# A change to a kernel

A Trainium2 kernel in Tile for eight cores. Each change is traced through the code before it is run; then its result is given, and at the end why.

## The reference

~~~python
import numpy as np
import jax
import jax.numpy as jnp
def _softmax(x, axis=-1):
    return jax.nn.softmax(x, axis=axis)
def _gelu(x):
    return jax.nn.gelu(x, approximate=True)
def _silu(x):
    return jax.nn.silu(x)
def _sigmoid(x):
    return jax.nn.sigmoid(x)
def _layernorm(x, axis=-1, eps=1e-05):
    m = jnp.mean(x, axis=axis, keepdims=True)
    v = jnp.var(x, axis=axis, keepdims=True)
    return (x - m) / jnp.sqrt(v + eps)
def _scatter_add(tgt, idx, src, axis=0):
    return tgt.at[idx].add(src)
def _segment_sum(src, seg, n):
    return jax.ops.segment_sum(src, seg, n)
kernel_name = 'mk_sandwich_d1_jaxref_r8_2ba04a'
def setup_float32(seed: int=0):
    np.random.seed(seed)
    _w = jnp.asarray
    def _L0_attn_setup():
        import jax, jax.numpy as jnp
        import numpy as np
        DIM = 512
        N_HEADS = 32
        N_KV_HEADS = 8
        HEAD_DIM = DIM // N_HEADS
        N_REP = N_HEADS // N_KV_HEADS
        THETA = 10000.0
        B, S = (4, 128)
        def _rope_cos_sin(seq_len):
            freqs = 1.0 / THETA ** (jnp.arange(0, HEAD_DIM, 2, dtype=jnp.float32) / HEAD_DIM)
            t = jnp.arange(seq_len, dtype=jnp.float32)
            ang = jnp.outer(t, freqs)
            return (jnp.cos(ang), jnp.sin(ang))
        def _apply_rope(x, cos, sin):
            xr = x[..., 0::2]
            xi = x[..., 1::2]
            c = cos[None, :, None, :]
            s = sin[None, :, None, :]
            out_r = xr * c - xi * s
            out_i = xr * s + xi * c
            return jnp.stack([out_r, out_i], axis=-1).reshape(x.shape)
        key = jax.random.key(0)
        ks = jax.random.split(key, 5)
        sc = 1.0 / np.sqrt(DIM).astype(np.float32)
        x = jax.random.normal(ks[0], (B, S, DIM), jnp.float32)
        wq = jax.random.normal(ks[1], (DIM, N_HEADS * HEAD_DIM), jnp.float32) * sc
        wk = jax.random.normal(ks[2], (DIM, N_KV_HEADS * HEAD_DIM), jnp.float32) * sc
        wv = jax.random.normal(ks[3], (DIM, N_KV_HEADS * HEAD_DIM), jnp.float32) * sc
        wo = jax.random.normal(ks[4], (N_HEADS * HEAD_DIM, DIM), jnp.float32) * sc
        return {'x': x, 'wq': wq, 'wk': wk, 'wv': wv, 'wo': wo}
    _L0_attn_in = _L0_attn_setup()
    def _L0_ffn_setup():
        import jax, jax.numpy as jnp
        import numpy as np
        BATCH, TOK, DIM, OUT = (4, 256, 512, 512)
        E, R, TOP_K = (8, 16, 2)
        SCALING = 16.0 / R
        key = jax.random.key(0)
        ks = jax.random.split(key, 6)
        return {'x': jax.random.normal(ks[0], (BATCH, TOK, DIM), dtype=jnp.float32), 'W_base': jax.random.normal(ks[1], (OUT, DIM), dtype=jnp.float32) / np.sqrt(DIM), 'b_base': jax.random.normal(ks[2], (OUT,), dtype=jnp.float32) * 0.01, 'W_gate': jax.random.normal(ks[3], (E, DIM), dtype=jnp.float32) * 0.01, 'A': jax.random.normal(ks[4], (E, R, DIM), dtype=jnp.float32) / np.sqrt(DIM), 'B': jax.random.normal(ks[5], (OUT, OUT // OUT * R * 0 + R), dtype=jnp.float32)[None].repeat(E, 0) * 0.0 + jax.random.normal(ks[5], (E, OUT, R), dtype=jnp.float32) * 0.02}
    _L0_ffn_in = _L0_ffn_setup()
    _d = {'L0_attn_x': _L0_attn_in['x'], 'L0_attn_wq': _L0_attn_in['wq'], 'L0_attn_wk': _L0_attn_in['wk'], 'L0_attn_wv': _L0_attn_in['wv'], 'L0_attn_wo': _L0_attn_in['wo'], 'L0_ffn_W_base': _L0_ffn_in['W_base'], 'L0_ffn_b_base': _L0_ffn_in['b_base'], 'L0_ffn_W_gate': _L0_ffn_in['W_gate'], 'L0_ffn_A': _L0_ffn_in['A'], 'L0_ffn_B': _L0_ffn_in['B']}
    _x0 = _d['L0_attn_x']
    _d['L0_attn_x'] = jax.random.normal(jax.random.fold_in(jax.random.key(0), 1), (4, 256, 512), dtype=_x0.dtype)
    del _x0
    return _d
def reference_float32(L0_attn_x, L0_attn_wq, L0_attn_wk, L0_attn_wv, L0_attn_wo, L0_ffn_W_base, L0_ffn_b_base, L0_ffn_W_gate, L0_ffn_A, L0_ffn_B):
    def _L0_attn_ref(x, wq, wk, wv, wo):
        import jax, jax.numpy as jnp
        import numpy as np
        DIM = 512
        N_HEADS = 32
        N_KV_HEADS = 8
        HEAD_DIM = DIM // N_HEADS
        N_REP = N_HEADS // N_KV_HEADS
        THETA = 10000.0
        B, S = (4, 128)
        def _rope_cos_sin(seq_len):
            freqs = 1.0 / THETA ** (jnp.arange(0, HEAD_DIM, 2, dtype=jnp.float32) / HEAD_DIM)
            t = jnp.arange(seq_len, dtype=jnp.float32)
            ang = jnp.outer(t, freqs)
            return (jnp.cos(ang), jnp.sin(ang))
        def _apply_rope(x, cos, sin):
            xr = x[..., 0::2]
            xi = x[..., 1::2]
            c = cos[None, :, None, :]
            s = sin[None, :, None, :]
            out_r = xr * c - xi * s
            out_i = xr * s + xi * c
            return jnp.stack([out_r, out_i], axis=-1).reshape(x.shape)
        bsz, seq_len, _ = x.shape
        q = (x @ wq).reshape(bsz, seq_len, N_HEADS, HEAD_DIM)
        k = (x @ wk).reshape(bsz, seq_len, N_KV_HEADS, HEAD_DIM)
        v = (x @ wv).reshape(bsz, seq_len, N_KV_HEADS, HEAD_DIM)
        cos, sin = _rope_cos_sin(seq_len)
        q = _apply_rope(q, cos, sin)
        k = _apply_rope(k, cos, sin)
        k = jnp.repeat(k, N_REP, axis=2)
        v = jnp.repeat(v, N_REP, axis=2)
        scores = jnp.einsum('bqhd,bkhd->bhqk', q, k) / np.float32(np.sqrt(HEAD_DIM))
        mask = jnp.triu(jnp.full((seq_len, seq_len), -jnp.inf, dtype=scores.dtype), k=1)
        scores = scores + mask
        attn = jax.nn.softmax(scores.astype(jnp.float32), axis=-1).astype(q.dtype)
        out = jnp.einsum('bhqk,bkhd->bqhd', attn, v).reshape(bsz, seq_len, N_HEADS * HEAD_DIM)
        return out @ wo
    def _L0_ffn_ref(x, W_base, b_base, W_gate, A, B):
        import jax, jax.numpy as jnp
        import numpy as np
        BATCH, TOK, DIM, OUT = (4, 256, 512, 512)
        E, R, TOP_K = (8, 16, 2)
        SCALING = 16.0 / R
        result = jnp.einsum('bnd,od->bno', x, W_base) + b_base
        logits = jnp.einsum('bnd,ed->bne', x, W_gate)
        probs = jax.nn.softmax(logits.astype(jnp.float32), axis=-1)
        top_p, top_i = jax.lax.top_k(probs, TOP_K)
        top_p = top_p / jnp.sum(top_p, axis=-1, keepdims=True)
        top_p = top_p.astype(x.dtype)
        route_w = jnp.sum(jax.nn.one_hot(top_i, E, dtype=x.dtype) * top_p[..., None], axis=-2)
        h = jnp.einsum('bnd,erd->bner', x, A)
        hw = h * route_w[..., None]
        delta = jnp.einsum('bner,eor->bno', hw, B)
        return result + delta * SCALING
    x = L0_attn_x
    x = x + _layernorm(_L0_attn_ref(_layernorm(x, axis=-1), L0_attn_wq, L0_attn_wk, L0_attn_wv, L0_attn_wo), axis=-1)
    x = x + _layernorm(_L0_ffn_ref(_layernorm(x, axis=-1), L0_ffn_W_base, L0_ffn_b_base, L0_ffn_W_gate, L0_ffn_A, L0_ffn_B), axis=-1)
    return x
_drawn_inputs = setup_float32
def setup_float32(seed=0):
    import zlib
    import numpy as np
    out = dict(_drawn_inputs(seed))
    spreads = {}
    factors = {'L0_ffn_b_base': 8.0}
    for name, (base, spread) in spreads.items():
        noise = np.random.default_rng([zlib.crc32(name.encode()), seed]).standard_normal(out[name].shape)
        drawn = base * np.exp(spread * noise) if base else spread * noise
        out[name] = jnp.asarray(drawn.astype(out[name].dtype))
    for name, factor in factors.items():
        out[name] = (out[name] * factor).astype(out[name].dtype)
    return out
def setup_inputs():
    return {k: jnp.asarray(v).astype(jnp.bfloat16) for k, v in setup_float32(0).items()}
def reference(**inputs):
    out = reference_float32(**{k: v.astype(jnp.float32) for k, v in inputs.items()})
    return jax.tree.map(lambda v: v.astype(jnp.bfloat16), out)
~~~

## The kernel

This version passes the check below. Lines that stand in the diff are not repeated here, as marked.

~~~python
# ... lines 1 to 3 stand in the diff
from concourse import mybir
from concourse.libnrt import PhysicalAddress, get_dma_mask_from_physical, logical_to_physical_core_id
BF = mybir.dt.bfloat16
F32 = mybir.dt.float32
ALU = mybir.AluOpType
ACT = mybir.ActivationFunctionType
AX = mybir.AxisListType
EPS = 1e-5
NEG = -1e30
P = 128
def input_shard_spec():
    return {"L0_attn_x": (("core_a", "core_b"), None, None)}
def _rope_np():
    freqs = 1.0 / 10000.0 ** (np.arange(0, 16, 2, dtype=np.float32) / 16)
    ang = np.outer(np.arange(256, dtype=np.float32), freqs)
    return np.cos(ang), np.sin(ang)
def _tables():
    cos, sin = _rope_np()
    d = np.arange(P) % 16
    C = cos[:, d // 2].T
    S = sin[:, d // 2].T
    perm = np.zeros((P, 2, 2, P), np.float32)
    for g in range(2):
        for j in range(4):
            for u in range(2):
                for e in range(16):
                    row = 16 * (4 * g + j)
                    col = 32 * j + 16 * u + e
                    perm[row + e, g, 0, col] = 1.0
                    perm[row + (e ^ 1), g, 1, col] = -1.0 if e % 2 == 0 else 1.0
    shared = np.concatenate([C, S, perm.reshape(P, 512)], axis=1)
    sg = np.where(d % 2 == 0, -1.0, 1.0)[:, None]
    per = []
    for h in range(2):
        toks = 2 * np.arange(P) + h
        half = (np.arange(P) % 32) // 16
        csq = np.where(half[:, None] == 0, C[:, toks], sg * S[:, toks])
        key = np.arange(P)[:, None]
        mA = (key <= toks[None, :64]).astype(np.float32)
        mB = (key + 128 <= toks[None, 64:]).astype(np.float32)
        mq = np.where(np.arange(256)[None, :] <= toks[:, None], 0.0, NEG)
        per.append(np.concatenate([csq, mA, mB, mq], axis=1))
    bf = ml_dtypes.bfloat16
    return shared.astype(bf), np.concatenate(per, axis=0).astype(bf)
def kernel(tc, ins, outs):
    nc = tc.nc
    x, out = ins["L0_attn_x"], outs[0]
# ... lines 51 to 63 stand in the diff
            return bank()[:].bitcast(BF)
        nc.scalar.preload_act_table_set("natural_log_exp_and_others")
        xt = sb("xt", [P, 2, 512], BF)
        wq = sb("wq", [P, 4, 512], BF)
        wqs = ins["L0_attn_wq"][:, :].rearrange("(p k) n -> p k n", k=4)
        wk = sb("wk", [P, 4, 128], BF)
        wv = sb("wv", [P, 4, 128], BF)
        tab = sb("tab", [P, 1024], BF)
        ptab = sb("ptab", [P, 256], BF)
        nc.sync.dma_start(out=xt[:, 0, :], in_=x[0, 0:128, :])
        nc.scalar.dma_start(out=xt[:, 1, :], in_=x[0, 128:256, :])
        nc.sync.dma_start(out=wq[:, 0:2, :], in_=wqs[:, 0:2, :])
        nc.scalar.dma_start(out=wq[:, 2:4, :], in_=wqs[:, 2:4, :])
        nc.scalar.dma_start(out=wk[:], in_=ins["L0_attn_wk"][:, :].rearrange("(p k) n -> p k n", k=4))
        hs = nc.sync.partition_id() % 2
        ha = nc.scalar.partition_id() % 2
        nc.sync.dma_start(out=ptab[:], in_=per_d[bass.ds(hs * 128, 128), 0:256])
        nc.sync.dma_start(out=tab[:], in_=sh_d[:, :])
        perm = tab[:, 512:1024].rearrange("p (g v c) -> p g v c", g=2, v=2)
        csq, mA, mB = ptab[:, 0:128], ptab[:, 128:192], ptab[:, 192:256]
        wo = sb("wo", [P, 4, 512], BF)
        nc.sync.dma_start(out=wo[:], in_=ins["L0_attn_wo"][:, :].rearrange("(c p) n -> p c n", p=P))
        nc.sync.dma_start(out=wv[:], in_=ins["L0_attn_wv"][:, :].rearrange("(p k) n -> p k n", k=4))
        xw = sb("xw", [P, 512], BF)
        nc.sync.dma_start(out=xw[:], in_=x[0].rearrange("(p two) n -> p two n", two=2)[:, bass.ds(hs, 1), :])
        wb = sb("wb", [P, 4, 512], BF)
        nc.sync.dma_start(out=wb[:], in_=ins["L0_ffn_W_base"][:, :].rearrange("(k p) n -> p k n", p=P))
        aa = sb("aa", [P, 512], BF)
        nc.sync.dma_start(out=aa[:], in_=ins["L0_ffn_A"][:, :, :].rearrange("e r d -> (e r) d"))
        wg = sb("wg", [8, 512], BF)
        nc.sync.dma_start(out=wg[:], in_=ins["L0_ffn_W_gate"][:, :])
        bl = sb("bl", [P, 4, 8, 16], BF)
        for k in range(4):
            nc.sync.dma_start(out=bl[:, k, :, :], in_=ins["L0_ffn_B"][:, :, :].rearrange("e (k p) r -> k p e r", p=P)[k])
        bb = sb("bb", [P, 512], BF)
        nc.sync.dma_start(out=bb[:], in_=ins["L0_ffn_b_base"][:].unsqueeze(0).to_broadcast([P, 512]))
        wz = sb("wz", [P, 512], BF)
        nc.vector.memset(wz[:], 0.0)
        epst = sb("epst", [P, 1])
        nc.vector.memset(epst[:], EPS)
        ones = sb("ones", [P, 2], BF)
        nc.vector.memset(ones[:, 0:1], 1.0)
        nc.vector.memset(ones[:, 1:2], -1.0 / 512)
        ev = [sb(f"ev{r}", [P, 512], BF) for r in range(1, 8)]
        for e in ev:
            nc.vector.memset(e[:], 0.0)
        def dummies(n, m=512):
            t = bank()
            for _ in range(n):
                nc.tensor.matmul(t[:, 0:m], lhsT=wz[:, 0:128], rhs=wz[:, 0:m], start=True, stop=True)
        dummies(9)
        ident = sb("ident", [P, P], BF)
        nc.gpsimd.memset(ident[:], 0.0)
        nc.gpsimd.affine_select(out=ident[:], in_=ident[:], compare_op=ALU.not_equal, fill=1.0, base=0, pattern=[[-1, P]], channel_multiplier=1)
        tie = sb("tie", [P, 136], BF)
        nc.gpsimd.iota(tie[:, 128:136], pattern=[[-1, 8]], base=7, channel_multiplier=0, allow_small_or_imprecise_dtypes=True)
        nc.gpsimd.memset(tie[:, 0:128], 0.0)
        nc.gpsimd.tensor_scalar(out=tie[:], in0=tie[:], scalar1=2.0 ** -16, scalar2=0.0, op0=ALU.mult, op1=ALU.add)
        v1 = sb("v1", [P, 2, 8, 17], BF)
        nc.gpsimd.memset(v1[:, :, :, 16:17], 1.0)
        pB = sb("pB", [P, 4, 8, 128], BF)
        nc.gpsimd.memset(pB[:, :, :, 0:64], 0.0)
        with tc.collective(replica_groups=[list(range(8))], shared_outs=[e[:] for e in ev], sems=7) as cc:
            wqr = sb("wqr", [P, 4, 4, 8, 2, 16], BF)
            def qsrc(k):
                return wq[:, k, :].rearrange("p (a r d) -> p r a d", a=8, r=4)
            def plain(eng, k):
                eng.tensor_copy(out=wqr[:, k, :, :, 0, :], in_=qsrc(k))
# ... lines 132 to 139 stand in the diff
            rs1 = [sb(f"rs1{t}", [P, 1]) for t in range(2)]
            xn = sb("xn", [P, 2, 512], BF)
            xv = xn[:].rearrange("p t (d k) -> p t k d", k=4)
            xnT = sb("xnT", [P, 4, 256], BF)
            xqT = sb("xqT", [P, 4, 128], BF)
            def stats(t):
                st = sb(f"st{t}", [P, 6])
                nc.vector.bn_stats(st[:], xt[:, t, :])
                nc.vector.bn_aggr(mv1[t][:], st[:])
                ln = sb(f"ln1{t}", [P, 1])
                nc.scalar.activation(out=ln[:], in_=mv1[t][:, 1:2], func=ACT.Ln, bias=epst[:], scale=1.0)
                nc.scalar.activation(out=rs1[t][:], in_=ln[:], func=ACT.Exp, scale=-0.5)
            def normx(t):
                nc.vector.tensor_scalar(out=xn[:, t, :], in0=xt[:, t, :], scalar1=mv1[t][:, 0:1], scalar2=rs1[t][:], op0=ALU.subtract, op1=ALU.mult)
            def tr(t):
                psb = bankb()[:, 0:512].rearrange("p (k n) -> p k n", k=4)
                for k in range(4):
# ... lines 157 to 252 stand in the diff
            def wmean():
                t = bank()
                for dc in range(4):
                    for oc in range(4):
                        nc.tensor.matmul(t[:, dc:dc + 1], lhsT=wb[:, oc, 128 * dc:128 * dc + 128], rhs=ones[:, 1:2], start=(oc == 0), stop=(oc == 3))
# ... lines 258 to 265 stand in the diff
                return psb
            def wTe(dc, psb, act=False):
                if act:
                    nc.scalar.activation(out=wbc[:, dc, :], in_=psb, func=ACT.Identity, bias=wmu[:, dc:dc + 1], scale=1.0)
                else:
                    nc.vector.tensor_scalar(out=wbc[:, dc, :], in0=psb, scalar1=wmu[:, dc:dc + 1], scalar2=None, op0=ALU.add)
            def agx():
                psb = bankb()[:, 0:544].rearrange("p (k n) -> p k n", k=4)
                for dc in range(4):
                    nc.tensor.transpose(psb[:, dc, 0:128], aa[:, 128 * dc:128 * dc + 128], ident[:])
                    nc.tensor.transpose(psb[:, dc, 128:136], wg[:, 128 * dc:128 * dc + 128], ident[0:8, 0:8])
                nc.vector.tensor_copy(out=agT[:], in_=psb)
            woc = sb("woc", [P, 4, 512], BF)
            cur, w = wo[:].rearrange("p (a b) n -> p a b n", b=2)[:, :, 1, :], 256
            while w >= 1:
                nxt = sb(f"wos{w}", [P, 2, w])
                nc.gpsimd.tensor_tensor(out=nxt[:], in0=cur[:, :, 0:w], in1=cur[:, :, w:2 * w], op=ALU.add)
                cur, w = nxt, w // 2
            nc.gpsimd.tensor_scalar(out=wom[:].rearrange("p (a b) -> p a b", b=2)[:, :, 1], in0=cur[:, :, 0], scalar1=-1.0 / 512, scalar2=0.0, op0=ALU.mult, op1=ALU.add)
            for c in (0, 2, 1, 3):
                nc.gpsimd.tensor_scalar(out=woc[:, c, :], in0=wo[:, c, :], scalar1=wom[:, c:c + 1], scalar2=1.0, op0=ALU.add, op1=ALU.mult)
            bsum = sb("bsum", [P, 1])
            bc = sb("bc", [P, 512], BF)
            def bias():
                bj = sb("bj", [P, 512], BF)
                nc.vector.tensor_scalar(out=bj[:], in0=bb[:], scalar1=-1.0 / 512, scalar2=0.0, op0=ALU.mult, op1=ALU.add, accum_out=bsum[:])
                nc.gpsimd.tensor_scalar(out=bc[:], in0=bb[:], scalar1=bsum[:], scalar2=1.0, op0=ALU.add, op1=ALU.mult)
            mvo = sb("mvo", [P, 2])
            xc = sb("xc", [P, 512])
            def own():
                sto = sb("sto", [P, 6])
# ... lines 297 to 346 stand in the diff
                c = sb("fl_c", [P, 32], BF)
                nc.gpsimd.tensor_tensor(out=c[:], in0=a[:], in1=b[:], op=ALU.mult)
                return c
            def sq_rstd(src, name, scale=1.0, bias=0.0):
                junk = sb(name + "_junk", [P, 512], BF)
                ss = sb(name + "_ss", [P, 1])
                nc.scalar.activation(out=junk[:], in_=src, func=ACT.Square, scale=scale, accum_out=ss[:])
                ln = sb(name + "_l", [P, 1])
                nc.scalar.activation(out=ln[:], in_=ss[:], func=ACT.Ln, bias=epst[:], scale=1.0 / 512)
                rs = sb(name + "_r", [P, 1])
                nc.scalar.activation(out=rs[:], in_=ln[:], func=ACT.Exp, scale=-0.5, bias=bias)
# ... lines 358 to 398 stand in the diff
                nb = sb(tag + "nb", [P, 1])
                nc.vector.tensor_scalar(out=nb[:], in0=m8[:, 0:1], scalar1=r2[:], scalar2=-1.0, op0=ALU.mult, op1=ALU.mult)
# ... lines 401 to 407 stand in the diff
                nc.vector.reciprocal(es[:], es[:])
                hw = sb(tag + "hw", [P, 8, 16], BF)
                nc.vector.scalar_tensor_tensor(out=hw[:], in0=ph[:, 0:128].rearrange("p (e r) -> p e r", e=8), scalar=es[:], in1=em[:].unsqueeze(2).to_broadcast([P, 8, 16]), op0=ALU.mult, op1=ALU.mult)
                for k in range(4):
                    nc.tensor.matmul(pr, lhsT=uT[:, k, :], rhs=wbc[:, k, :], start=(k == 0), stop=False)
                nc.tensor.matmul(pr, lhsT=ds[:], rhs=bc[:], start=False, stop=False)
                psb = bankb()
                nc.tensor.transpose(psb[:, 0:128], hw[:].rearrange("p e r -> p (e r)"), ident[:])
                hT = sb(tag + "hT", [P, 128], BF)
                nc.vector.tensor_copy(out=hT[:], in_=psb[:, 0:128])
                nc.tensor.matmul(pr, lhsT=hT[:], rhs=wbc[:, 4, :], start=False, stop=True)
                if prep:
                    fc = safe_flag()
                    pf = bank()
                    nc.tensor.matmul(pf[0:1, 0:32], lhsT=ones[:, 0:1], rhs=fc[:], start=True, stop=True)
                    with nc.allow_low_precision(reason="counts up to 4096"):
                        nc.vector.tensor_reduce(out=flag[:], in_=pf[0:1, 0:32], op=ALU.add, axis=AX.X)
                _, r3 = sq_rstd(pr, tag + "n3", scale=r2[:], bias=b2[:])
                nc.vector.scalar_tensor_tensor(out=mine[:], in0=pr, scalar=r3[:], in1=x1[:], op0=ALU.mult, op1=ALU.add)
            tail("", True)
            good = nc.values_load(flag[0:1, 0:1], min_val=0, max_val=32 * P)
# ... lines 429 to 441 stand in the diff
                            nc.vector.tensor_reduce(out=mx[:], in_=sm[:], op=ALU.max, axis=AX.X)
                            nc.vector.tensor_scalar(out=mx[:], in0=mx[:], scalar1=-0.25, scalar2=None, op0=ALU.mult)
                            pq = sb("f_pq", [P, 256], BF)
                            den = sb("f_den", [P, 1])
                            nc.scalar.activation(out=pq[:], in_=sm[:], func=ACT.Exp, scale=0.25, bias=mx[:], accum_out=den[:])
                            psb = bankb()[:, 0:256]
                            for c in range(2):
# ... lines 449 to 460 stand in the diff
                eng.dma_start(out=ob[r // 2, r % 2], in_=src[:])
            store(nc.sync, 0, mine)
            for arm in tc.SwitchCoreId([mybir.EngineType.Pool], n=256):
                rank = arm.logical % 8
                phys = [logical_to_physical_core_id(arm.logical - rank + r, arm.node_id_4, trn_type="TRN2") for r in range(8)]
                masks = [get_dma_mask_from_physical(q, phys[0]) for q in phys]
                if rank:
                    pa = PhysicalAddress.from_phys(phys[0])
                    cc.remote_dma(ev[rank - 1][:], mine[:], remote_sem=cc.sems[rank - 1], pid=pa.pnc, routing_id=pa.rid, dma_engine_mask=masks[rank])
                else:
                    cc.wait_entry_barrier(synchronizes=[e[:] for e in ev])
                    for r in range(1, 8):
                        cc.wait_inc(cc.sems[r - 1], bin(masks[r]).count("1"), acquire=[ev[r - 1][:]])
        for n, r in enumerate((1, 2, 4, 3, 6, 5, 7)):
            store(nc.scalar if n % 2 == 0 else nc.sync, r, ev[r - 1])
~~~

## The check

Each version is built for the chip and then run in the instruction-level simulator with its race detector on. The run must end, and the outputs must be finite and agree with the reference within bounds. A version can fail by a data race, a semaphore race, a deadlock, NaN or inf, wrong values, a read of memory that it has not written, or a refusal by the build. The simulator fills memory that was never written with NaN and refuses most reads of bytes that still belong to an earlier tile. Tile gives a tile its slot at its first write; tiles of one tag take their slots in the order in which the code first writes them, while other ready work may be reordered; a deadlock over slots is found when the kernel is built.

## Change 1, to the kernel above

~~~diff
--- before.py
+++ after.py
@@ -1,3 +1,4 @@
+from contextlib import ExitStack
 import numpy as np
 import ml_dtypes
 import concourse.bass as bass
@@ -51,13 +52,17 @@
     sh_np, per_np = _tables()
     sh_d = nc.inline_tensor(sh_np, name="tab_shared")
     per_d = nc.inline_tensor(per_np, name="tab_per")
-    with tc.sbuf_pool(name="w", bufs=1) as wp, tc.psum_pool(name="pp", bufs=2) as pp, \
-            tc.psum_pool(name="po", bufs=1) as op_, tc.psum_pool(name="pm", bufs=2) as pm, \
-            tc.manual_schedule():
+    with tc.sbuf_pool(name="w", bufs=1) as wp, tc.psum_pool(name="po", bufs=1) as op_, \
+            tc.psum_pool(name="pm", bufs=2) as pm, ExitStack() as stack, tc.manual_schedule():
+        pools = {}
+        def psum(name, shape):
+            if "now" in pools:
+                pools.pop("now").close()
+            pools["now"] = stack.enter_context(ExitStack())
+            pool = pools["now"].enter_context(tc.psum_pool(name=name, bufs=4 * 512 // shape[1], reuse_waits="tile"))
+            return lambda: pool.tile(shape, F32, name=name)
         def sb(name, shape, dt=F32):
             return wp.tile(shape, dt, name=name)
-        def pair():
-            return pp.tile([P, 1024], F32, name="pair")
         def bank():
             return pm.tile([P, 512], F32, name="bank")
         def bankb():
@@ -132,8 +137,8 @@
             def swap(cp, k, b):
                 cp(out=wqr[:, k, :, :, 1, :].rearrange("p r a (i b) -> p r a i b", b=2)[:, :, :, :, b],
                    in_=qsrc(k).rearrange("p r a (i b) -> p r a i b", b=2)[:, :, :, :, 1 - b])
-            plain(nc.gpsimd, 0)
-            plain(nc.gpsimd, 1)
+            for k in range(4):
+                plain(nc.gpsimd, k)
             sc = nc.scalar.copy
             vc = nc.vector.tensor_copy
             mv1 = [sb(f"mv1{t}", [P, 2]) for t in range(2)]
@@ -157,96 +162,95 @@
                     nc.tensor.transpose(psb[:, k, :], xv[:, t, k, :], ident[:])
                 nc.vector.tensor_copy(out=xnT[:, :, 128 * t:128 * (t + 1)], in_=psb)
                 nc.scalar.copy(out=xqT[:, :, 64 * t:64 * t + 64].unsqueeze(3), in_=psb.rearrange("p k (i two) -> p k i two", two=2)[:, :, :, bass.ds(ha, 1)])
+            early = psum("pe", [P, 512])
             stats(0)
             swap(sc, 0, 0)
             stats(1)
             normx(0)
-            plain(nc.vector, 2)
             normx(1)
             swap(sc, 0, 1)
             swap(sc, 1, 0)
             tr(0)
-            plain(nc.vector, 3)
+            tr(1)
             swap(sc, 1, 1)
-            tr(1)
             dummies(2)
             swap(vc, 3, 0)
             swap(vc, 3, 1)
+            swap(vc, 2, 1)
             swap(sc, 2, 0)
-            swap(sc, 2, 1)
-            kp = pair()
+            kp, kq = early(), [early(), early()]
             for k in range(4):
                 nc.tensor.matmul(kp[:, 0:256], lhsT=wk[:, k, :], rhs=xnT[:, k, :], start=(k == 0), stop=(k == 3))
             kCS = sb("kCS", [P, 2, 256], BF)
             nc.vector.tensor_tensor(out=kCS[:], in0=kp[:, 0:256].unsqueeze(1).to_broadcast([P, 2, 256]), in1=tab[:, 0:512].rearrange("p (v n) -> p v n", v=2), op=ALU.mult)
             q32 = sb("q32", [P, 2, 4, 128], BF)
-            k32 = sb("k32", [P, 2, 256], BF)
-            qp = pair()
-            def qproj(g):
-                dst = qp[:, 512 * g:512 * g + 512].rearrange("p (r q) -> p r q", r=4)
-                for r in range(4):
+            k32 = [sb(f"k32{g}", [P, 256], BF) for g in range(2)]
+            qp = [early(), bank()]
+            def qproj(g, rs):
+                for r in rs:
                     for k in range(4):
-                        nc.tensor.matmul(dst[:, r, :], lhsT=wqr[:, k, r, 4 * g:4 * g + 4].rearrange("p j v d -> p (j v d)"), rhs=xqT[:, k, :], start=(k == 0), stop=(k == 3))
-                nc.vector.tensor_tensor(out=q32[:, g, :, :], in0=dst, in1=csq.unsqueeze(1).to_broadcast([P, 4, 128]), op=ALU.mult)
-            qproj(0)
+                        nc.tensor.matmul(qp[g][:, 128 * r:128 * r + 128], lhsT=wqr[:, k, r, 4 * g:4 * g + 4].rearrange("p j v d -> p (j v d)"), rhs=xqT[:, k, :], start=(k == 0), stop=(k == 3))
+            def qrope(g):
+                nc.vector.tensor_tensor(out=q32[:, g, :, :], in0=qp[g][:].rearrange("p (r q) -> p r q", r=4), in1=csq.unsqueeze(1).to_broadcast([P, 4, 128]), op=ALU.mult)
+            qproj(0, range(4))
             for g in range(2):
-                o = kp[:, 512 + 256 * g:768 + 256 * g]
-                nc.tensor.matmul(o, lhsT=perm[:, g, 0, :], rhs=kCS[:, 0, :], start=True, stop=False)
-                nc.tensor.matmul(o, lhsT=perm[:, g, 1, :], rhs=kCS[:, 1, :], start=False, stop=True)
-            nc.scalar.copy(out=k32[:], in_=kp[:, 512:1024].rearrange("p (g n) -> p g n", g=2))
+                nc.tensor.matmul(kq[g][:, 0:256], lhsT=perm[:, g, 0, :], rhs=kCS[:, 0, :], start=True, stop=False)
+                nc.tensor.matmul(kq[g][:, 0:256], lhsT=perm[:, g, 1, :], rhs=kCS[:, 1, :], start=False, stop=True)
+                nc.scalar.copy(out=k32[g][:], in_=kq[g][:, 0:256])
+            qrope(0)
             wom = sb("wom", [P, 4])
-            for c in (0, 2):
+            def womean(c):
                 wj = sb(f"wj{c}", [P, 512], BF)
                 nc.vector.tensor_scalar(out=wj[:], in0=wo[:, c, :], scalar1=-1.0 / 512, scalar2=0.0, op0=ALU.mult, op1=ALU.add, accum_out=wom[:, c:c + 1])
-            qproj(1)
-            po = op_.tile([P, 1024], F32, name="po")
-            pog = po[:].rearrange("p (g n) -> p g n", g=2)
+            womean(0)
+            womean(2)
+            po = [op_.tile([P, 4, 4, 17], F32, name=f"po{g}") for g in range(2)]
             pA = sb("pA", [P, 4, 8, 128], BF)
             on = sb("on", [P, 2, 2, 128], BF)
             oT = sb("oT", [P, 4, 128], BF)
-            rda = sb("rda", [P, 2, 2, 8])
+            rda = sb("rda", [P, 2, 16])
+            def rows(j):
+                return slice(32 * j, 32 * j + 32)
             def sA(i, g):
                 t = pair()
                 for jj in range(2):
-                    js = slice(64 * i + 32 * jj, 64 * i + 32 * jj + 32)
-                    nc.tensor.matmul(t[:, 512 * jj:512 * jj + 512], lhsT=k32[js, g, 0:128], rhs=q32[js, g, :, :], start=True, stop=True)
+                    js = rows(2 * i + jj)
+                    nc.tensor.matmul(t[:, 512 * jj:512 * jj + 512], lhsT=k32[g][js, 0:128], rhs=q32[js, g, :, :], start=True, stop=True)
                 return t
-            def sB(i):
+            def sB(i, g):
                 t = pair()
-                for g in range(2):
-                    for jj in range(2):
-                        js = slice(64 * i + 32 * jj, 64 * i + 32 * jj + 32)
-                        nc.tensor.matmul(t[:, 512 * jj + 256 * g:512 * jj + 256 * g + 256], lhsT=k32[js, g, 128:256], rhs=q32[js, g, :, 64:128], start=True, stop=True)
+                for jj in range(2):
+                    js = rows(2 * i + jj)
+                    nc.tensor.matmul(t[:, 512 * jj:512 * jj + 256], lhsT=k32[g][js, 128:256], rhs=q32[js, g, :, 64:128], start=True, stop=True)
                 return t
-            def eA(i, g, t, jjs=(0, 2)):
-                n = jjs[1] - jjs[0]
-                dst = pA[:, 2 * i + jjs[0]:2 * i + jjs[1], 4 * g:4 * g + 4, :]
-                nc.scalar.activation(out=dst, in_=t[:, 512 * jjs[0]:512 * jjs[1]].rearrange("p (j r q) -> p j r q", q=128, r=4), func=ACT.Exp, scale=0.25)
-                sl = dst[:, :, :, 0:64]
-                nc.vector.tensor_tensor(out=sl, in0=sl, in1=mA.unsqueeze(1).unsqueeze(1).to_broadcast([P, n, 4, 64]), op=ALU.mult)
-            def eB(i, t):
-                dst = pB[:, 2 * i:2 * i + 2, :, 64:128].rearrange("p j h q -> p (j h) q")
-                nc.scalar.activation(out=dst, in_=t[:].rearrange("p (h q) -> p h q", q=64), func=ACT.Exp, scale=0.25)
-                nc.vector.tensor_tensor(out=dst, in0=dst, in1=mB.unsqueeze(1).to_broadcast([P, 16, 64]), op=ALU.mult)
-            def av(j, gs=(0, 1)):
-                for g in gs:
+            def eA(i, g, t):
+                dst = pA[:, 2 * i:2 * i + 2, 4 * g:4 * g + 4, :]
+                nc.scalar.activation(out=dst, in_=t[:].rearrange("p (j r q) -> p j r q", q=128, r=4), func=ACT.Exp, scale=0.25)
+            def mskA(i, g):
+                sl = pA[:, 2 * i:2 * i + 2, 4 * g:4 * g + 4, 0:64]
+                nc.vector.tensor_tensor(out=sl, in0=sl, in1=mA.unsqueeze(1).unsqueeze(1).to_broadcast([P, 2, 4, 64]), op=ALU.mult)
+            def eB(i, g, t):
+                dst = pB[:, 2 * i:2 * i + 2, 4 * g:4 * g + 4, 64:128]
+                nc.scalar.activation(out=dst, in_=t[:].rearrange("p (j n) -> p j n", j=2)[:, :, 0:256].rearrange("p j (r q) -> p j r q", q=64), func=ACT.Exp, scale=0.25)
+            def mskB(i, g):
+                sl = pB[:, 2 * i:2 * i + 2, 4 * g:4 * g + 4, 64:128]
+                nc.vector.tensor_tensor(out=sl, in0=sl, in1=mB.unsqueeze(1).unsqueeze(1).to_broadcast([P, 2, 4, 64]), op=ALU.mult)
+            def av(i, g, src, c):
+                for j in (2 * i, 2 * i + 1):
                     for r in range(4):
-                        o = pog[:, g, 17 * (4 * j + r):17 * (4 * j + r) + 17]
-                        nc.tensor.matmul(o, lhsT=pA[:, j, 4 * g + r, :], rhs=v1[:, 0, 4 * g + j, :], start=True, stop=False, skip_group_check=True)
-                        nc.tensor.matmul(o, lhsT=pB[:, j, 4 * g + r, :], rhs=v1[:, 1, 4 * g + j, :], start=False, stop=True, skip_group_check=True)
-            def flip(i, gs=(0, 1)):
-                psb = bankb()[:, 0:256].rearrange("p (g q) -> p g q", g=2)
-                for g in gs:
-                    nc.tensor.transpose(psb[:, g, :], on[:, g, i, :], ident[:])
-                sl = slice(gs[0], gs[-1] + 1)
-                nc.vector.tensor_copy(out=oT[:].rearrange("p (g i) q -> p g i q", g=2)[:, sl, i, :], in_=psb[:, sl, :])
-            def norm(i, gs=(0, 1)):
-                sl, n = slice(gs[0], gs[-1] + 1), len(gs)
-                src = pog[:, sl, 136 * i:136 * i + 136].rearrange("p g (h e) -> p g h e", e=17)
-                rd = rda[:, i, sl, :].unsqueeze(3)
-                nc.vector.reciprocal(rd, src[:, :, :, 16:17])
-                nc.vector.tensor_tensor(out=on[:, sl, i, :].rearrange("p g (h e) -> p g h e", e=16), in0=src[:, :, :, 0:16], in1=rd.to_broadcast([P, n, 8, 16]), op=ALU.mult)
-                flip(i, gs)
+                        nc.tensor.matmul(po[g][:, j, r, :], lhsT=src[:, j, 4 * g + r, :], rhs=v1[:, c, 4 * g + j, :], start=(c == 0), stop=(c == 1), skip_group_check=True)
+            def flip(g, iis):
+                psb = bankb()[:, 0:256].rearrange("p (i q) -> p i q", i=2)
+                for i in iis:
+                    nc.tensor.transpose(psb[:, i, :], on[:, g, i, :], ident[:])
+                sl = slice(iis[0], iis[-1] + 1)
+                nc.vector.tensor_copy(out=oT[:, 2 * g + iis[0]:2 * g + iis[-1] + 1, :], in_=psb[:, sl, :])
+            def norm(g, iis):
+                lo, hi = iis[0], iis[-1] + 1
+                src = po[g][:, 2 * lo:2 * hi, :, :].rearrange("p j r e -> p (j r) e")
+                rd = rda[:, g, 8 * lo:8 * hi].unsqueeze(2)
+                nc.vector.reciprocal(rd, src[:, :, 16:17])
+                nc.vector.tensor_tensor(out=on[:, g, lo:hi, :].rearrange("p i (h e) -> p (i h) e", e=16), in0=src[:, :, 0:16], in1=rd.to_broadcast([P, 8 * (hi - lo), 16]), op=ALU.mult)
             wbc = sb("wbc", [P, 5, 512], BF)
             agT = sb("agT", [P, 4, 136], BF)
             wmu = sb("wmu", [P, 5])
@@ -258,8 +262,8 @@
                 for k in range(4):
                     nc.tensor.matmul(t[:, 4:5], lhsT=bl[:, k, :, :].rearrange("p e r -> p (e r)"), rhs=ones[:, 1:2], start=(k == 0), stop=(k == 3))
                 nc.vector.tensor_copy(out=wmu[:], in_=t[:, 0:5])
-            def wT(dc):
-                psb = bankb()[:, 0:512]
+            def wT(dc, mk=None):
+                psb = (mk or bank)()[:].bitcast(BF)[:, 0:512]
                 for oc in range(4):
                     src = wb[:, oc, 128 * dc:128 * dc + 128] if dc < 4 else bl[:, oc, :, :].rearrange("p e r -> p (e r)")
                     nc.tensor.transpose(psb[:, 128 * oc:128 * oc + 128], src, ident[:])
@@ -297,50 +301,67 @@
                 nc.vector.bn_stats(sto[:], xw[:])
                 nc.vector.bn_aggr(mvo[:], sto[:])
                 nc.vector.tensor_scalar(out=xc[:], in0=xw[:], scalar1=mvo[:, 0:1], scalar2=None, op0=ALU.subtract)
-            def warm(n):
-                for _ in range(n):
-                    nc.tensor.matmul(po[:, 272:512], lhsT=wz[:, 0:128], rhs=wz[:, 0:240], start=True, stop=True, skip_group_check=True)
+            qproj(1, (0, 1))
+            pair = psum("pp", [P, 1024])
             a00 = sA(0, 0)
+            b00 = sB(0, 0)
+            qproj(1, (2, 3))
+            qrope(1)
             vp = bank()
             for c in range(2):
                 for k in range(4):
                     nc.tensor.matmul(vp[:, 128 * c:128 * c + 128], lhsT=xnT[:, k, 128 * c:128 * c + 128], rhs=wv[:, k, :], start=(k == 0), stop=(k == 3))
+            eA(0, 0, a00)
+            eB(0, 0, b00)
             nc.vector.tensor_copy(out=v1[:, :, :, 0:16], in_=vp[:, 0:256].rearrange("p (c g d) -> p c g d", c=2, d=16))
+            a10 = sA(1, 0)
+            mskA(0, 0)
+            eA(1, 0, a10)
+            dummies(1)
+            b10 = sB(1, 0)
+            mskB(0, 0)
+            eB(1, 0, b10)
+            agx()
+            av(0, 0, pA, 0)
+            av(0, 0, pB, 1)
             a01 = sA(0, 1)
-            eA(0, 0, a00)
-            b0 = sB(0)
-            agx()
+            mskA(1, 0)
+            eA(0, 1, a01)
             own()
-            eA(0, 1, a01)
-            warm(4)
-            a10 = sA(1, 0)
-            eB(0, b0)
+            b01 = sB(0, 1)
+            mskB(1, 0)
+            eB(0, 1, b01)
             wmean()
-            w0 = wT(0)
-            b1 = sB(1)
-            warm(4)
-            av(0)
-            av(1)
-            eA(1, 0, a10)
-            norm(0)
+            dummies(2)
+            av(1, 0, pA, 0)
+            av(1, 0, pB, 1)
             a11 = sA(1, 1)
-            eB(1, b1)
-            wTe(0, w0)
-            warm(4)
-            av(2, (0,))
-            av(3, (0,))
-            bias()
-            eA(1, 1, a11, (0, 1))
-            av(2, (1,))
-            eA(1, 1, a11, (1, 2))
+            norm(0, (0, 1))
+            mskA(0, 1)
+            eA(1, 1, a11)
+            flip(0, (0, 1))
+            b11 = sB(1, 1)
+            mskB(0, 1)
+            eB(1, 1, b11)
+            dummies(2)
+            av(0, 1, pA, 0)
+            av(0, 1, pB, 1)
+            mskA(1, 1)
+            late = psum("pt", [P, 512])
+            w = [wT(0, late), wT(1, late)]
+            wTe(0, w[0], act=True)
+            wTe(1, w[1], act=True)
             norm(1, (0,))
-            warm(2)
-            av(3, (1,))
+            mskB(1, 1)
+            av(1, 1, pA, 0)
+            av(1, 1, pB, 1)
+            flip(1, (0,))
             norm(1, (1,))
+            flip(1, (1,))
             flag = sb("flag", [1, 1], mybir.dt.int32)
             def safe_flag():
                 a = sb("fl_a", [P, 32])
-                src = rda[:].rearrange("p i g h -> p (i g h)")
+                src = rda[:].rearrange("p g h -> p (g h)")
                 nc.gpsimd.tensor_scalar(out=a[:], in0=src, scalar1=2.0 ** -60, scalar2=None, op0=ALU.is_ge)
                 b = sb("fl_b", [P, 32])
                 nc.gpsimd.tensor_scalar(out=b[:], in0=src, scalar1=2.0 ** 60, scalar2=None, op0=ALU.is_le)
@@ -358,41 +379,51 @@
                 return ln, rs
             mine = sb("mine", [P, 512], BF)
             def tail(tag, prep):
-                big = pair()
-                ps, pr = big[:, 0:512], big[:, 512:1024]
-                for i, c in enumerate((0, 2, 1, 3)):
-                    nc.tensor.matmul(ps, lhsT=oT[:, c, :], rhs=woc[:, c, :], start=(i == 0), stop=(i == 3))
+                ps, pr = late(), bank()
+                ps, pr = ps[:], pr[:]
+                for c in range(4):
+                    nc.tensor.matmul(ps, lhsT=oT[:, c, :], rhs=woc[:, c, :], start=(c == 0), stop=(c == 3))
                 if prep:
-                    w = [wT(1)]
-                    wTe(1, w[0])
-                    w.append(wT(2))
-                    wTe(2, w[1])
+                    w.append(wT(2, late))
+                    wTe(2, w[2])
+                    w.append(wT(3, late))
+                    wTe(3, w[3])
+                    bias()
+                    dummies(4)
                 _, r1 = sq_rstd(ps, tag + "n1")
                 u = sb(tag + "u", [P, 512], BF)
-                nc.vector.scalar_tensor_tensor(out=u[:], in0=ps, scalar=r1[:], in1=xc[:], op0=ALU.mult, op1=ALU.add)
-                ph = pair()
+                uT = sb(tag + "uT", [P, 4, 128], BF)
+                for i in range(2):
+                    sl = slice(256 * i, 256 * i + 256)
+                    nc.vector.scalar_tensor_tensor(out=u[:, sl], in0=ps[:, sl], scalar=r1[:], in1=xc[:, sl], op0=ALU.mult, op1=ALU.add)
+                ph = late()
                 nc.tensor.matmul(ph[:, 0:136], lhsT=ident[:], rhs=tie[:], start=True, stop=False)
-                if prep:
-                    w.append(wT(3))
-                    wTe(3, w[2], act=True)
-                ln2, r2 = sq_rstd(u[:], tag + "n2")
+                sa, sb_ = sb(tag + "sa", [P, 1]), sb(tag + "sb", [P, 1])
+                junk = sb(tag + "junk", [P, 512], BF)
+                nc.scalar.activation(out=junk[:, 0:256], in_=u[:, 0:256], func=ACT.Square, accum_out=sa[:])
+                nc.gpsimd.tensor_scalar(out=sa[:], in0=sa[:], scalar1=1.0 / 512, scalar2=EPS, op0=ALU.mult, op1=ALU.add)
+                nc.scalar.activation(out=junk[:, 256:512], in_=u[:, 256:512], func=ACT.Square, accum_out=sb_[:])
+                ln2 = sb(tag + "ln2", [P, 1])
+                r2 = sb(tag + "r2", [P, 1])
                 s2 = sb(tag + "s2", [P, 1])
+                nc.scalar.activation(out=ln2[:], in_=sb_[:], func=ACT.Ln, bias=sa[:], scale=1.0 / 512)
+                nc.scalar.activation(out=r2[:], in_=ln2[:], func=ACT.Exp, scale=-0.5)
                 nc.scalar.activation(out=s2[:], in_=ln2[:], func=ACT.Exp, scale=0.5)
-                uT = sb(tag + "uT", [P, 4, 128], BF)
-                psb = bankb()[:, 0:512]
-                for k in range(4):
-                    nc.tensor.transpose(psb[:, 128 * k:128 * k + 128], u[:, 128 * k:128 * k + 128], ident[:])
-                nc.vector.tensor_copy(out=uT[:], in_=psb.rearrange("p (k n) -> p k n", k=4))
-                x1 = sb(tag + "x1", [P, 512])
-                nc.gpsimd.tensor_scalar(out=x1[:], in0=u[:], scalar1=mvo[:, 0:1], scalar2=1.0, op0=ALU.add, op1=ALU.mult)
+                for i in range(2):
+                    psb = late()[:].bitcast(BF)[:, 0:256]
+                    for k in range(2):
+                        nc.tensor.transpose(psb[:, 128 * k:128 * k + 128], u[:, 256 * i + 128 * k:256 * i + 128 * k + 128], ident[:])
+                    nc.vector.tensor_copy(out=uT[:, 2 * i:2 * i + 2, :], in_=psb.rearrange("p (k n) -> p k n", k=2))
                 b2 = sb(tag + "b2", [P, 1])
                 nc.gpsimd.tensor_scalar(out=b2[:], in0=ln2[:], scalar1=-0.5, scalar2=0.0, op0=ALU.mult, op1=ALU.add)
                 ds = sb(tag + "ds", [P, 128], BF)
                 nc.gpsimd.tensor_scalar(out=ds[:], in0=ident[:], scalar1=s2[:], scalar2=0.0, op0=ALU.mult, op1=ALU.add)
+                x1 = sb(tag + "x1", [P, 512])
+                nc.gpsimd.tensor_scalar(out=x1[:], in0=u[:], scalar1=mvo[:, 0:1], scalar2=1.0, op0=ALU.add, op1=ALU.mult)
                 for k in range(4):
                     nc.tensor.matmul(ph[:, 0:136], lhsT=uT[:, k, :], rhs=agT[:, k, :], start=False, stop=(k == 3))
                 if prep:
-                    w.append(wT(4))
+                    w.append(wT(4, late))
                 lg = ph[:, 128:136]
                 m8 = sb(tag + "m8", [P, 8])
                 nc.vector.max(m8[:], lg)
@@ -401,7 +432,7 @@
                 e8 = sb(tag + "e8", [P, 8])
                 nc.scalar.activation(out=e8[:], in_=lg, func=ACT.Exp, scale=r2[:], bias=nb[:])
                 if prep:
-                    wTe(4, w[3], act=True)
+                    wTe(4, w[4], act=True)
                 em = sb(tag + "em", [P, 8])
                 es = sb(tag + "es", [P, 1])
                 nc.vector.scalar_tensor_tensor(out=em[:], in0=lg, scalar=m8[:, 1:2], in1=e8[:], op0=ALU.is_ge, op1=ALU.mult, accum_out=es[:])
@@ -429,13 +460,13 @@
             with tc.If(good < 32 * P):
                 mq = sb("mq", [P, 256], BF)
                 nc.sync.dma_start(out=mq[:], in_=per_d[bass.ds(hs * 128, 128), 256:512])
-                for i in range(2):
-                    for g in range(2):
+                for g in range(2):
+                    for i in range(2):
                         for h8 in range(8):
                             j, r = 2 * i + h8 // 4, h8 % 4
                             js = slice(32 * j, 32 * j + 32)
                             t = bank()
-                            nc.tensor.matmul(t[:, 0:256], lhsT=q32[js, g, r, :], rhs=k32[js, g, :], start=True, stop=True)
+                            nc.tensor.matmul(t[:, 0:256], lhsT=q32[js, g, r, :], rhs=k32[g][js, :], start=True, stop=True)
                             sm = sb("f_sm", [P, 256])
                             nc.vector.tensor_tensor(out=sm[:], in0=t[:, 0:256], in1=mq[:], op=ALU.add)
                             mx = sb("f_mx", [P, 1])
@@ -449,12 +480,12 @@
                                 nc.tensor.transpose(psb[:, 128 * c:128 * c + 128], pq[:, 128 * c:128 * c + 128], ident[:])
                             pT = sb("f_pT", [P, 256], BF)
                             nc.vector.tensor_copy(out=pT[:], in_=psb)
-                            o = pog[:, g, 16 * h8:16 * h8 + 16]
+                            o = po[g][:, j, r, 0:16]
                             for c in range(2):
                                 nc.tensor.matmul(o, lhsT=pT[:, 128 * c:128 * c + 128], rhs=v1[:, c, 4 * g + j, 0:16], start=(c == 0), stop=(c == 1))
                             nc.vector.reciprocal(den[:], den[:])
                             nc.vector.tensor_scalar(out=on[:, g, i, 16 * h8:16 * h8 + 16], in0=o, scalar1=den[:], scalar2=None, op0=ALU.mult)
-                    flip(i)
+                    flip(g, (0, 1))
                 tail("f_", False)
             ob = out[:, :, :].rearrange("b (p two) f -> b two p f", two=2)
             def store(eng, r, src):
~~~

### Trace

1. Hunks in diff order.
- Imports: `ExitStack` is added.
- Pools: `pp` (2 x 2 banks) gives way to `psum(name, shape)`, which closes the last pool and opens one with `bufs=4 * 512 // shape[1]`. `po` and `pm` stay.
- `wqr`: GpSimd now does `plain` for k = 0 to 3.
- Projections: `kp, kq` and `qp[0]` come from `early`, and `qp[1]` from `bank`. `k32` becomes two tiles, `po` two tiles `[P, 4, 4, 17]`, and `rda` `[P, 2, 16]`.
- Scores: `sA`, `sB`, `eA`, `eB`, `mskA` and `mskB` work per (i, g). `av(i, g, src, c)` splits its two contributions over two calls.
- `flip` and `norm` take g and a list of i.
- `wT` takes a tile maker.
- Main sequence: reordered; `warm` is removed, and `pair` and `late` open mid-way.
- Tail: `ps`, `ph`, `psb` and the `w` tiles come from `late`, `pr` from `bank`. The second statistic is taken in halves.
- Fallback: g becomes the outer loop, using `k32[g]` and `po[g]`.

2. PSUM space. A `[P, 512]` pool has 4 x 1 bank and a `[P, 1024]` pool 2 x 2 banks, so 4 either way. `po0` and `po1` hold 16 x 17 x 4 = 1088 bytes each, padded to one bank, so 2. `pm` is 2. The total is 8 of 8, which fits.

3. Could a tile outlive its closed pool? `pe` holds kp (last read at `kCS`), kq[0] and kq[1] (read by the `k32` copies) and qp[0] (read by `qrope(0)`). All precede `pair = psum("pp", ...)`. `qproj(1, ...)` writes `qp[1]`, from `pm`. The last users of `pp`, `eA(1, 1, a11)` and `eB(1, 1, b11)`, are written before `late = psum("pt", ...)`. No tile is used after its pool closes.

4. Slots of `pair`, two of them. The order is a00, b00, a10, b10, a01, b01, a11, b11. a10 needs a00 free, and `eA(0, 0, a00)` stands before it. b10 needs `eB(0, 0, b00)`, also earlier. a01 needs `eA(1, 0, a10)`, b01 needs `eB(1, 0, b10)`, and a11 and b11 need `eA(0, 1, a01)` and `eB(0, 1, b01)`. Every release is written before the write that needs it.

5. Slots of `late`, four. First writes run w0, w1, ps, w2, w3, ph, psb, psb, w4. At w3, w0 has been read by `wTe(0, w[0], act=True)`; at ph, w1 has been read. The psb tiles can take the slots of w2 and ps once `wTe(2, w[2])` and both halves of `u` are done. Only ph lives long, until `hw`. For `pm`, `pr` is first written after `dummies(4)` and lives until `mine`; `psb` and `pf` then take turns on the other slot. There is no cycle.

6. Is `wqr` completely written? Swaps on ScalarE: (0,0), (0,1), (1,0), (1,1), (2,0). On VectorE: (3,0), (3,1), (2,1). All eight, with four `plain`. GpSimd copies SBUF to SBUF only, which is legal.

7. Does `eB` read unwritten PSUM? `sB` writes columns 0:256 and 512:768. `eB` reads `[:, :, 0:256]` of the two halves, the same columns. The two row tiles of each `sA` or `sB` go to different banks (`512 * jj`), so that collision does not arise.

8. `av` by hand. The call `av(0, 0, pA, 0)` runs j = 0, 1 and r = 0 to 3: eight matmuls, each `start=(c == 0)` true and `stop` false, into `po[0][:, j, r, :]`. Their columns are 0:17, 17:34, up to 119:136 of one bank. The call `av(0, 0, pB, 1)` then runs the same eight with `start` false. Before the change, each pA matmul was followed at once by its pB partner, so only one group was open at a time.

Are eight open groups in one bank safe? In the Trainium skill's page on PSUM, a matmul with the first flag clears the written-bits of the whole 2 KiB bank on the quadrants it writes, and a later one without it overwrites where the bit is clear. All outputs here cover 128 partitions, hence all quadrants.

First trip: (0,0) sets the bits of columns 0:17. The start of (0,1) clears them and sets 17:34. Middle trip: (1,0) leaves only 68:85 set. Last: (1,3) leaves only 119:136 set. The pB matmuls then overwrite groups (0,0) to (1,2) and add only into (1,3). Seven of eight heads lose their pA part. `skip_group_check=True` does not restore the bits. The other three (i, g) pairs behave alike. TensorE matmuls complete in program order, so this holds on every schedule.

9. What is left in the seven heads? Output partitions are queries. `nc.gpsimd.memset(pB[:, :, :, 0:64], 0.0)` makes the pB part exactly 0 for queries 0 to 63, and `eB` writes only 64:128. So for partitions 0 to 63 all 17 columns become 0, the denominator in column 16 included.

In `norm(0, (0, 1))`, `nc.vector.reciprocal(rd, src[:, :, 16:17])` takes 1/0 = inf. The following `tensor_tensor` multiplies 0 by inf, so `on` holds NaN. Queries 64 to 127 have finite but wrong values.

10. Does the fallback hide it? `safe_flag` tests `rda` with `is_le` 2^60, which inf fails, so `good` is below 4096 and `tc.If(good < 32 * P)` is taken. That branch recomputes `on` by a row-wise softmax and runs `tail("f_", False)`, rewriting `mine`. Each of its groups finishes before the next `start`, so its values look right. The final output may therefore be finite and correct. The inf and NaN on the way remain: they pass through `flip`, `oT`, `ps` and the first tail before the branch. A check of intermediate finiteness meets them in the reciprocal's output, when the following `tensor_tensor` reads it.

11. The rest. `flip` fills oT slots 0, 1, 2, 3 over three calls. `rda` is filled by 16 + 8 + 8 columns before `safe_flag`. `Ln` receives sum_b/512 + (sum_a/512 + EPS), equal to the old argument. `w` indices 0 to 4 match their `wTe` calls. `bias()` in the tail precedes the `bc` matmul. No further fault shows.

12. Weighing. The fault of step 8 is certain under the bank-wide clear: seven heads in eight lose the first key block, and half their rows divide by zero. The first visible effect is inf from the reciprocal, then NaN. Wrong final values are less likely, since the fallback replaces them. A pass would need intermediate non-finite values to be tolerated. The forecast is a failure by inf or NaN on the way.

Verdict before the run: it produces NaN or inf (chance of passing: 14 in 100).

### Result

The version produced NaN or inf.

~~~text
concourse.bass_interp.WorkerFailure: Worker process crashed during simulation: 1 (exit code 1), 2 (exit code 1), 3 (exit code 1), 4 (exit code 1), 5 (exit code 1), 6 (exit code 1), 7 (exit code 1), 8 (exit code 1)
Worker 1 raised bass_rust.NonfiniteError: rda_289 has 14336 nonfinite elements, 43.75%
(The other workers' errors are in this exception's `raised`, and on stderr.)
~~~

## Trying a fix

Steps 8 and 9 found this fault. The message's 43.75% of `rda` is their 7/8 of the heads times 64/128 query rows. A repair must give each `po[g]` bank one start, at `c`, `j` and `r` all 0; the split `av` calls can stay.

~~~diff
--- before.py
+++ after.py
@@ -239,5 +239,5 @@
                 for j in (2 * i, 2 * i + 1):
                     for r in range(4):
-                        nc.tensor.matmul(po[g][:, j, r, :], lhsT=src[:, j, 4 * g + r, :], rhs=v1[:, c, 4 * g + j, :], start=(c == 0), stop=(c == 1), skip_group_check=True)
+                        nc.tensor.matmul(po[g][:, j, r, :], lhsT=src[:, j, 4 * g + r, :], rhs=v1[:, c, 4 * g + j, :], start=(c == 0 and j == 0 and r == 0), stop=(c == 1), skip_group_check=True)
             def flip(g, iis):
                 psb = bankb()[:, 0:256].rearrange("p (i q) -> p i q", i=2)
~~~

The single start clears the bank before anything accumulates. Every other pA matmul meets clear bits, overwrites its own 17 columns and sets them; the pB matmul then adds. This rests on the start matmul staying first in the TensorE queue. Space and slots do not change. The remaining risk is a race or value error in the reordered tail that the first failure hid, which seems small. Chance of passing: 87 in 100.

The patched version passed the check.

The run confirms that the one changed `start` expression is enough in the simulator; the patched version was not run on a chip. The patch cures the fault, adds no order and keeps the split `av` calls. "A repair must give each `po[g]` bank one start" is too strict: a further start at `j == 2`, `r == 0`, `c == 0` would also do, since the groups of j = 0 and 1 are complete by then.

## Why change 1 failed

The deciding rule is on the Trainium skill's PSUM page: a first matmul clears the written-bits of its whole 2 KiB bank in the quadrants it writes, and a later matmul overwrites wherever a bit is clear. The earlier kernel was protected because it ran each pB matmul directly after its pA matmul.

The bits would be lost in hardware too, but each inf fails `is_le` in `safe_flag`, so `tc.If(good < 32 * P)` recomputes the attention and `mine` (not run). On a chip the fallback would therefore likely still give right outputs; the simulator stops earlier, at the inf in `rda`.

The trace in hindsight. Step 8 decided it, with its trip through the bits, and step 9 carried it to 1/0 in column 16; both hold.

The result settles the doubt in steps 10 and 12 about whether a non-finite intermediate is tolerated: the run stopped at `rda`. It leaves open whether the fallback's output would be right, since the run shows no result of that branch. No second fault was named, and the patched version, which changes only the `start` expression, passed.

To carry over. When a change leaves several accumulation groups open at once in one PSUM bank, replay the written-bits over the whole bank: a later start in the same quadrants makes the next matmul of each unfinished group overwrite instead of add.
